# A change to a kernel

A Trainium2 kernel in raw Bass. Each change is traced through the code before it is run; then its result is given, and at the end why.

## The inputs

The reference program's inputs, by name, type and shape:

~~~text
x: float32 [16, 128, 512]
ctx_1024: float32 [16, 128, 256]
fside_BxSx2_0: float32 [16, 128, 2]
L0_xattn_Wq: float32 [512, 512]
L0_xattn_Wkv: float32 [256, 1024]
L0_xattn_Wout: float32 [512, 512]
L0_xattn_bout: float32 [512]
L0_ffn_gate_w: float32 [16, 512]
L0_ffn_bias: float32 [16]
L0_ffn_shared_w1: float32 [352, 512]
L0_ffn_shared_w3: float32 [352, 512]
L0_ffn_shared_w2: float32 [512, 352]
L0_ffn_w1: float32 [16, 352, 512]
L0_ffn_w3: float32 [16, 352, 512]
L0_ffn_w2: float32 [16, 512, 352]
~~~

## The kernel

This version passes the check below. Parts that the changes do not touch are left out, as marked.

~~~python
from contextlib import ExitStack
from math import pi
import concourse.bass as bass
from concourse import mybir
F32 = mybir.dt.float32
F16 = mybir.dt.float16
U32 = mybir.dt.uint32
I32 = mybir.dt.int32
ACT = mybir.ActivationFunctionType
ALU = mybir.AluOpType
AX_X = mybir.AxisListType.X
P = 128
B = 16
DIM, CTX_DIM = 512, 256
KC, KCC = DIM // P, CTX_DIM // P
HEADS, HD = 32, 16
PAIRS = HEADS // 2
STACK = 4 * HD
CH = 4
NCH = HEADS // CH
HALF = HEADS // 2
RING = 4
PLACED = 8
SUB = 2
COUNTED, TABLED = 5, 11
ROT = HD // 2
E, TOPK = 16, 2
INNER = 352
W13 = 2 * INNER
ICH = [(0, P), (P, P), (2 * P, INNER - 2 * P)]
T = B * P
GROUPS = B * TOPK
LEAST = (T * TOPK) // (SUB * P)
TILES = LEAST + E - 1
SUBS = SUB * TILES
SHARED = B // SUB
# ... lines 37 to 55 left out
def build(nc, x, ctxT, pos, wq, wkv, wo, bout, gateT, gbias, s13, s2, e13, e2, out):
    with ExitStack() as stack:
        def sb(name, shape, dt=F32):
            return stack.enter_context(nc.sbuf_tensor(name, shape, dt))
        def ps(name, shape, dt=F32):
            return stack.enter_context(nc.psum_tensor(name, shape, dt))
        def sem(name):
            return stack.enter_context(nc.semaphore(name))
        xn2_dram = nc.dram_tensor("xn2_dram", [T, 2 * DIM], F16, kind="Internal").ap()
        xn2T_dram = nc.dram_tensor("xn2T_dram", [T, 2 * DIM], F16, kind="Internal").ap()
        stream = sb("stream", [P, B, DIM])
# ... lines 67 to 69 left out
        parts = used_twice[:, 8 * DIM:12 * DIM].bitcast(F16).rearrange("p (h k) -> p h k", k=STACK)
# ... lines 71 to 77 left out
        ident16 = sb("ident16", [P, P], F16)
        before = sb("before", [P, P], F16)
        ones16 = sb("ones16", [P, P], F16)
# ... lines 81 to 86 left out
        ctx_sb = sb("ctx_sb", [P, 2, KCC, P])
# ... lines 88 to 92 left out
        rot = sb("rot", [P, 2 * DIM])
        swp = sb("swp", [P, 2 * DIM])
        used_twice_too = sb("used_twice_too", [P, 10 * DIM])
        kT = used_twice_too[:, 4 * DIM:6 * DIM].bitcast(F16).rearrange("p (m t) -> p m t", t=P)
        qT = used_twice_too[:, 8 * DIM:10 * DIM].bitcast(F16).rearrange("p (m t) -> p m t", t=P)
# ... lines 98 to 100 left out
        negmax = sb("negmax", [P, 2, STACK], F16)
        negmaxT = sb("negmaxT", [P, P], F16)
# ... lines 103 to 150 left out
        w13 = sb("w13", [P, 2, KC, W13])
        w2 = sb("w2", [P, 2, len(ICH), DIM])
# ... lines 153 to 159 left out
        def split_in(words):
            at = words.bitcast(F16)
            return (at[:, 0:2 * KC * W13].rearrange("p (a c n) -> p a c n", a=2, c=KC),
                    at[:, 2 * KC * W13:].rearrange("p (a c n) -> p a c n", a=2, c=len(ICH)))
        split = {0: split_in(used_twice_too[:, 0:each]), 1: split_in(used_twice[:, each:2 * each]),
                 "shared": split_in(used_twice[:, 0:each])}
        xe = sb("xe", [P, 2, 2, DIM], F16)
        xeT = sb("xeT", [P, 2, 2, KC, P], F16)
        act_g = sb("act_g", [P, INNER])
        hidden = sb("hidden", [P, len(ICH) * P])
        hiddenT = sb("hiddenT", [P, 2, len(ICH), P], F16)
        xn2_parts = sb("xn2_parts", [P, 2, 2, DIM], F16)
# ... lines 172 to 184 stand in the diff
        p_table = p_v[:, 0:2 * SUBS]
        w_o = sem("w_o"); w_hi = sem("w_hi"); w_lo = sem("w_lo"); ctx_hi = sem("ctx_hi"); ctx_lo = sem("ctx_lo"); w_q = sem("w_q"); w_kv = sem("w_kv"); w_late = sem("w_late"); w_shared = sem("w_shared")
        x_early = sem("x_early"); x_late = sem("x_late"); pos_loaded = sem("pos_loaded")
        ctx_loaded = sem("ctx_loaded")
        cleared = sem("cleared"); ident_ready = sem("ident_ready"); consts = sem("consts"); zeroed = sem("zeroed")
        trig = sem("trig"); sines = sem("sines"); rot_setup = sem("rot_setup"); tables_ready = sem("tables_ready"); w_bout = sem("w_bout");
        ln1_step = sem("ln1_step"); rstd1_ready = sem("rstd1_ready")
        xnT_done = sem("xnT_done"); xnT_hi = sem("xnT_hi"); xnT_lo = sem("xnT_lo")
        q_done = sem("q_done"); k_done = sem("k_done"); v_done = sem("v_done"); v_ready = sem("v_ready")
# ... lines 194 to 203 stand in the diff
        shifted = sem("shifted"); exp_ready = sem("exp_ready")
        pv_done = sem("pv_done"); summed_v_kept = sem("summed_v_kept"); recip_ready = sem("recip_ready")
        spread_done = sem("spread_done"); attn_ready = sem("attn_ready")
# ... lines 207 to 210 left out
        xn2_stored = sem("xn2_stored"); xn2T_stored = sem("xn2T_stored"); gate_done = sem("gate_done"); logits_kept = sem("logits_kept")
# ... lines 212 to 218 left out
        hi13 = sem("hi13"); lo13 = sem("lo13")
        hi2 = sem("hi2"); lo2 = sem("lo2")
        sems = TileSems(sem)
        out_stored = sem("out_stored"); y_added = sem("y_added")
        x_t = x.rearrange("b p d -> p b d")
        block = stack.enter_context(nc.Block())
# ... lines 225 to 234 stand in the diff
            def step(b, par):
                def on(d, part, *args):
                    if isinstance(b, int) and b + d == 0 and part in ahead:
                        return
                    if not isinstance(b, int) or 0 <= b + d < B:
                        part(b + d, (par + d) % 2, *args)
                body(b, on)
            for b in range(first, loop_from):
                step(b, b % 2)
            with eng.Fori(0, loops) as r:
                for u in range(2):
                    step(r * 2 + (loop_from + u), (loop_from + u) % 2)
            for b in range(loop_from + 2 * loops, last + 1):
                step(b, b % 2)
# ... lines 249 to 251 left out
        def pairs(body, eng, ahead=None, halves=False):
            kinds = ["shared"] * SHARED + ["routed"] * TILES + [None] * 2
            parts = [(u,) for u in range(SUB)] if halves else [()]
# ... lines 255 to 288 left out
        def _(sp):
            sp.nop().then_inc(xn2_stored, 16)
            sp.dma_start(stream[:, 0:1, :], x_t[:, 0:1, :]).then_inc(x_early, 16)
            sp.dma_start(wkv_in, wkv.rearrange("(c p) n -> p c n", p=P)).then_inc(w_kv, 16)
            sp.dma_start(ctx_sb[:, 0], ctxT[0].rearrange("(c p) t -> p c t", p=P)).then_inc(ctx_loaded, 16)
            sp.dma_start(wq_in, wq.rearrange("(c p) n -> p c n", p=P)).then_inc(w_q, 16)
            sp.wait_ge(ctx_loaded, 16)
            sp.wait_ge(x_early, 16)
# ... lines 297 to 306 stand in the diff
                sp.wait_ge(xn2_lo, b + 1)
                sp.wait_ge(xn2_stored, b * 16 + 16)
                sp.dma_start(xn2_dram[bass.ds(b * P, P)], xn2_parts[:, par].rearrange("p a d -> p (a d)")).then_inc(xn2_stored, 16)
            def store_xn2T(b, par):
# ... lines 311 to 313 left out
                sp.dma_start(xn2T_dram[bass.ds(b * P, P)], xn2T[:].rearrange("p a c t -> p (a c t)")).then_inc(xn2T_stored, 16)
            def load_ctx(b, half):
                if later(b, 2):
# ... lines 317 to 336 stand in the diff
                new = {"cond": sp.value_load(tile_new[0:1, bass.ds(j - SHARED, 1)], min_val=0, max_val=1)} if kept else {}
                return e, new
            def load_weights(j, par, kept):
                e, new = expert_of(j, kept)
                done = split_no(j - 2) if kept else 1
                sp.wait_ge(lo13, done * KC)
                sp.dma_start(w13[:, par], e13[bass.ds(e, 1)].rearrange("o (c p) n -> p (o c) n", p=P), **new).then_inc(w13_loaded[par], 16)
                sp.wait_ge(lo2, done * len(ICH))
                sp.dma_start(w2[:, par, 0:2, :], e2[bass.ds(e, 1), 0:2 * P].rearrange("o (c p) n -> p (o c) n", p=P), **new).then_inc(w2_loaded[par], 16)
                sp.dma_start(w2[0:ICH[2][1], par, 2, :], e2[bass.ds(e, 1), 2 * P:INNER].rearrange("o p n -> (o p) n"), **new).then_inc(w2_loaded[par], 16)
            FIRST = SHARED // 2
            def ahead(j, par, kinds):
# ... lines 349 to 363 left out
        def _(pe):
            def xn_transpose(b, par):
# ... lines 366 to 370 left out
                for c in range(KC):
                    mm = pe.transpose(p_tr[:, c, :], xn[:, c * P:(c + 1) * P], ident[:])
                mm.then_inc(xnT_done, 1)
            PARTS = [(0, 0), (0, 1), (1, 0)]
            def product(to, rows, w, c, last):
                for r_part, w_part in PARTS:
                    mm = pe.matmul(to, rows[:, r_part, c, :], w[:, w_part, c, :],
                                   start=(c == 0 and r_part + w_part == 0), stop=(c == last and r_part == 1))
                return mm
            def project_q(b, par, c):
# ... lines 381 to 385 left out
                mm = product(p_qk[:], xnT, wq16, c, KC - 1)
                if c == KC - 1:
                    mm.then_inc(q_done, 1)
            def project_k(b, par, c):
# ... lines 390 to 395 left out
                mm = product(p_qk[:], ctx16[:, par], wkv16[:, :, :, 0:DIM], c, KCC - 1)
                if c == KCC - 1:
                    mm.then_inc(k_done, 1)
            def project_v(b, par, c):
                if c == 0:
                    pe.wait_ge(ctx_lo, b + 1)
                    if later(b, 1):
                        pe.wait_ge(v_ready, b)
                    if later(b, 3):
                        pe.wait_ge(ln2_step, b * 5 - 14)
# ... lines 406 to 432 stand in the diff
                        mm = pe.matmul(p_scored(2 * cc + a)[:, n * P:(n + 1) * P], qT[rows, CH * cc + n, :], kT[rows, CH * cc + n, :], start=True, stop=True)
# ... lines 434 to 446 stand in the diff
                        pe.matmul(p_scored(2 * cc + a)[:, n * P:(n + 1) * P], kT[rows, CH * cc + n, :], qT[rows, CH * cc + n, :], start=True, stop=False)
                    for a in range(2):
                        rows, at = slice(a * STACK, (a + 1) * STACK), a * STACK + CH * cc + n
                        mm = pe.matmul(p_scored(2 * cc + a)[:, n * P:(n + 1) * P], ident16[rows, at:at + 1].broadcast_to([STACK, P]), negmaxT[rows, :], start=False, stop=True)
                mm.then_inc(shifted, 1)
            def weigh_values(b, par, i):
# ... lines 453 to 462 left out
                for c in (2 * i, 2 * i + 1):
# ... lines 464 to 466 left out
                    for n in range(CH):
                        mm = pe.matmul(pv_sum[2 * HD * n:2 * HD * (n + 1), :], sum_row[:, c % 4, :], prob[:, c % RING, n * P:(n + 1) * P],
                                       start=False, stop=(c % 4 == 3), skip_group_check=True)
                mm.then_inc(pv_done, 1)
            def spread_recip(b, par, half):
                pe.wait_ge(recip_ready, b * 2 + half + 1)
                for n in range(2):
                    mm = pe.matmul(p_pv[:, n * P:(n + 1) * P], spread_to[:, n, :], recip[:], start=True, stop=True)
                mm.then_inc(spread_done, 1)
            def project_out(b, par, c):
                if c == 0:
                    pe.wait_ge(attnT_lo, b + 1)
                    if not later(b, 1):
                        pe.wait_ge(w_lo, KCC + 2 * KC)
                    last_v = B if isinstance(b, int) and b + 3 > B else b + 3
                    pe.wait_ge(v_ready, last_v)
                    if isinstance(b, int) and b + 3 > B:
                        pe.wait_ge(ln2_step, b * 5 - 4)
                mm = product(p_v[:], attnT, wo16, c, KC - 1)
                if c == KC - 1:
# ... lines 487 to 494 stand in the diff
                    for c in range(KC):
                        mm = pe.transpose(p_xT[:, a, c, :], xn2_parts[:, par, a, c * P:(c + 1) * P], ident16[:])
                mm.then_inc(xn2T_done, 1)
            def gate_logits(b, par):
                pe.wait_ge(xn2T_ready, b + 1)
                if not later(b, 1):
                    pe.wait_ge(gate_parts, 2)
                for c in range(KC):
                    mm = product(p_tr[:, 0, 0:E], xn2T, gate16, c, KC - 1)
                mm.then_inc(gate_done, 1)
# ... lines 505 to 545 stand in the diff
                    for c in range(KC):
                        mm = pe.transpose(p_xT[:, a, c, :], xe[:, u, a, c * P:(c + 1) * P], ident16[:])
                mm.then_inc(sems.xeT_done, 1)
            def rows_by(w, p_out, at, u):
                for c in range(KC):
                    for x_part, w_part in PARTS:
                        mm = pe.matmul(p_out, xeT[:, u, x_part, c, :], w[:, w_part, c, at:at + INNER],
                                       start=(c == 0 and x_part + w_part == 0), stop=(c == KC - 1 and x_part == 1))
                return mm
            def gate(n, u, j, par, kind):
                if kind == "shared":
                    pe.wait_ge(sems.xT_loaded[u], j * 16 + 16)
                else:
                    pe.wait_ge(sems.xeT_ready, n - (B - 1))
                    pe.wait_ge(lo13, split_no(j) * KC)
                rows_by(split["shared" if kind == "shared" else par][0], p_g, 0, u).then_inc(sems.g_done, 1)
            def up(n, u, j, par, kind):
                rows_by(split["shared" if kind == "shared" else par][0], p_u, INNER, u).then_inc(sems.u_done, 1)
            def hidden_transpose(n):
                pe.wait_ge(sems.hidden_ready, n + 1)
                for c in range(len(ICH)):
                    mm = pe.transpose(p_hT[:, c * P:(c + 1) * P], hidden[:, c * P:(c + 1) * P], ident[:])
                mm.then_inc(sems.hT_done, 1)
            def down(n, u, j, par, kind):
# ... lines 570 to 576 left out
                for c, (i, k) in enumerate(ICH):
                    for h_part, w_part in PARTS:
                        mm = pe.matmul(p_y[u][:], hiddenT[0:k, h_part, c, :], w[0:k, w_part, c, :],
                                       start=(c == 0 and h_part + w_part == 0), stop=(c == len(ICH) - 1 and h_part == 1))
                mm.then_inc(sems.y_done, 1)
            def count():
# ... lines 583 to 589 left out
                for g in range(GROUPS):
                    mm = pe.matmul(p_total, ones16[:], mask16[:, g, :], start=(g == 0), stop=(g == GROUPS - 1))
                mm.then_inc(counted, 1)
            def place():
                pe.wait_ge(placed, GROUPS // PLACED + 1)
                for g in range(GROUPS):
                    pe.matmul(p_table, row_is[:, g, :], number_at[:, g].rearrange("p k t -> p (k t)"), start=(g == 0), stop=False)
                    mm = pe.matmul(p_table[:, SUBS:2 * SUBS], row_is[:, g, :], gate_lo_at[:, g, :], start=False, stop=(g == GROUPS - 1))
                mm.then_inc(table_made, 1)
            def pair(j, par, kinds):
                for u in range(SUB):
                    n = j * SUB + u
                    following = (n + 1, 1, j, par, kinds[0]) if u == 0 else (n + 1, 0, j + 1, 1 - par, kinds[1])
# ... lines 603 to 610 stand in the diff
                    down(n, u, j, par, kinds[0])
                    if kinds[0] == "shared" and n == 0:
                        xn2_transpose(B - 1, 1)
                    if kinds[0] == "shared":
                        if n == COUNTED:
# ... lines 616 to 632 stand in the diff
        def _(act):
            def xnT_copy(b, par):
                act.wait_ge(xnT_done, b + 1)
                if later(b, 1):
                    act.wait_ge(q_done, b)
                act.copy(xnT[:, 0], p_tr[:]).then_inc(xnT_hi, 1)
            def v_copy(b, par):
                act.wait_ge(v_done, b + 1)
                if later(b, 2):
                    act.wait_ge(pv_done, b * 4 - 4)
                act.activation(v_part[:, par], p_v[:].rearrange("p (m a d) -> p m a d", a=2, d=HD), ACT.Copy, scale=1 / W_SCALE).then_inc(v_ready, 1)
# ... lines 644 to 668 stand in the diff
                    act.wait_ge(pv_done, b * 4 + (c // 2 - 1))
                act.activation(prob[:, c % RING, :], p_scored(c)[:], ACT.Exp, scale=SCALE).then_inc(exp_ready, 1)
            def summed_v_copy(b, par, half):
                act.wait_ge(pv_done, b * 4 + (2 * half + 2))
                if later(b, 1):
                    act.wait_ge(attn_ready, b * 2 - 1 + half)
                act.copy(summed_v[:, half], p_pv[:, 0:3 * P]).then_inc(summed_v_kept, 1)
# ... lines 676 to 680 left out
            def xn2T_copy(b, par):
                act.wait_ge(xn2T_done, b + 1)
                if later(b, 1):
                    act.wait_ge(gate_done, b)
                    act.wait_ge(xn2T_stored, b * 16)
                act.copy(xn2T[:], p_xT).then_inc(xn2T_ready, 1)
            def xn2_high(b, par):
# ... lines 688 to 693 left out
            def ctx_high(b, par):
# ... lines 695 to 699 left out
            def weights_high(to, rows, chunks, loaded):
                act.wait_ge(loaded, 16)
                for c in range(chunks):
                    act.activation(to[:, 0, c], rows[:, c], ACT.Copy, scale=W_SCALE).then_inc(w_hi, 1)
            def split_shared13():
                act.wait_ge(w_shared, 3 * 16)
                act.wait_ge(q_done, B)
                act.wait_ge(k_done, B)
                act.wait_ge(v_done, B)
# ... lines 709 to 716 stand in the diff
                act.wait_ge(gate_done, b + 1)
                act.activation(logits[:, bass.ds(b, 1), :], p_tr[:, 0:1, 0:E], ACT.Copy, scale=1 / W_SCALE).then_inc(logits_kept, 1)
# ... lines 719 to 724 stand in the diff
            act.activation(cos_t[:].rearrange("p b (r two) -> p b r two", two=2)[:, :, :, 0], turns[:], ACT.Sin).then_inc(sines, 1)
# ... lines 726 to 757 stand in the diff
                    act.activation(gate16[:, 0], gate_sb[:], ACT.Copy, scale=W_SCALE).then_inc(gate_parts, 1)
                if isinstance(b, int) and b == B + 1:
                    split_shared13()
            def xeT_copy(n, u):
                act.wait_ge(sems.xeT_done, n - (B - 1))
                act.wait_ge(sems.u_done, n - 1)
                act.copy(xeT[:, u], p_xT).then_inc(sems.xeT_ready, 1)
            def gate_act(n):
                act.wait_ge(sems.g_done, n + 1)
                if later(n, 1):
# ... lines 768 to 774 stand in the diff
                    act.wait_ge(sems.y_done, n)
                act.copy(hiddenT[:, 0], p_hT.rearrange("p (c t) -> p c t", t=P)).then_inc(sems.hT_hi, 1)
            def w13_high(j, par, c):
                if c == 0:
                    if isinstance(j, int) and j == SHARED:
# ... lines 780 to 782 left out
                act.activation(split[par][0][:, 0, c], w13[:, par, c], ACT.Copy, scale=W_SCALE).then_inc(hi13, 1)
# ... lines 784 to 793 left out
            def scores_of_experts():
                act.wait_ge(logits_kept, B)
                act.activation(score[:], logits[:], ACT.Exp, scale=-1.0).then_inc(gate_exp, 1)
            def pair(j, par, kinds):
                n = j * SUB
                split_next = kinds[1] == "routed"
                hT_high(n)
                if split_next:
                    w13_high(j + 1, 1 - par, 0)
# ... lines 803 to 809 stand in the diff
                    w13_high(j + 1, 1 - par, 3)
                if kinds[1] == "shared":
                    load_rows(n + 2, 0)
                elif kinds[1]:
                    xeT_copy(n + 2, 0)
                if kinds[0] == "shared" and n == 0:
                    xn2T_copy(B - 1, 1)
# ... lines 817 to 833 left out
        def _(dve):
# ... lines 835 to 854 left out
            def ln1_norm(b, par):
# ... lines 856 to 866 left out
            def xnT_low(b, par):
# ... lines 868 to 877 left out
            def turn(rows, at, b, done, turned, kept):
                dve.wait_ge(done, b + 1)
                if later(b, 1):
                    dve.wait_ge(kept, b)
                cos_b = cos_t[:, bass.ds(b, 1), :].broadcast_to([P, HEADS, HD])
                dve.tensor_tensor(rot[:, at:at + DIM].rearrange("p (h d) -> p h d", d=HD), rows.rearrange("p (h d) -> p h d", d=HD), cos_b, ALU.mult).then_inc(turned, 1)
                r4 = rows.rearrange("p (h r two) -> p h r two", two=2, r=ROT)
                s4 = swp[:, at:at + DIM].rearrange("p (h r two) -> p h r two", two=2, r=ROT)
                t4 = sin_t[:, bass.ds(b, 1), :].rearrange("p o (r two) -> p o r two", two=2)
# ... lines 887 to 906 stand in the diff
                    dve.wait_ge(negT_done, b)
                at = CH * (c // 2)
                dve.tensor_reduce(negmax[:, c % 2, at:at + CH], p_scored(c)[:].rearrange("p (h t) -> p h t", t=P),
                                  AX_X, ALU.max, negate=True).then_inc(max_ready, 1)
            def neg_copy(b, par):
# ... lines 912 to 918 stand in the diff
                    dve.wait_ge(spread_done, b * 2 + half)
                dve.reciprocal(recip[:], summed_v[:, half, 2 * P:3 * P]).then_inc(recip_ready, 1)
            def normalise(b, par, half):
                dve.wait_ge(spread_done, b * 2 + half + 1)
                if later(b, 1):
                    dve.wait_ge(attnT_lo, b)
                dve.tensor_tensor(attn[:, half], p_pv[:, 0:2 * P], summed_v[:, half, 0:2 * P], ALU.mult).then_inc(attn_ready, 1)
            def w2_low(to, par, c):
# ... lines 927 to 932 left out
            def split_shared13(chunks):
                dve.wait_ge(w_shared, 3 * 16)
                for c in chunks:
                    dve.wait_ge(hi13, c + 1)
                    w13_low(split["shared"], 0, c)
# ... lines 938 to 948 left out
            half = ROT // 2
# ... lines 950 to 970 left out
            dve.tensor_scalar(cos_p[:, :, :, 1], cos_p[:, :, :, 0], 1 / W_SCALE, None, ALU.mult)
            dve.tensor_scalar(sin_p[:, :, :, 0], sin_p[:, :, :, 1], -1 / W_SCALE, None, ALU.mult).then_inc(tables_ready, 1)
            dve.wait_ge(tables_ready, 1)
            dve.tensor_scalar(cos_p[:, :, :, 0], cos_p[:, :, :, 0], 1 / W_SCALE, None, ALU.mult)
            dve.tensor_scalar(sin_p[:, :, :, 1], sin_p[:, :, :, 1], 1 / W_SCALE, None, ALU.mult).then_inc(tables_ready, 1)
            dve.wait_ge(tables_ready, 2)
            weights_low(wq16, wq_in, KC, KCC)
# ... lines 978 to 1017 stand in the diff
                dve.wait_ge(sems.u_done, n + 1)
                if later(n, 1):
                    dve.wait_ge(sems.hT_done, n)
                dve.tensor_tensor(hidden[:, 0:INNER], p_u, act_g[:], ALU.mult).then_inc(sems.hidden_ready, 1)
            def hT_low(n):
                dve.wait_ge(sems.hT_hi, n + 1)
                dve.tensor_tensor(hiddenT[:, 1], p_hT.rearrange("p (c t) -> p c t", t=P), hiddenT[:, 0], ALU.subtract).then_inc(sems.hT_lo, 1)
# ... lines 1025 to 1075 left out
            def tiles_make():
                dve.wait_ge(counted, 1)
                rows = SUB * P
# ... lines 1079 to 1106 left out
            def gates_of(part):
                to, of = ((number_at[:, :, 1, :], gate_hi), (gate_lo_at, gate_lo))[part]
# ... lines 1109 to 1160 left out
        def _(pool):
# ... lines 1162 to 1164 left out
            def rstd1_make(b, par):
                rstd(ln1_step, b * 4 + 3, rstd1, mv1, rstd1_ready)
            def rstd2_make(b, par):
                rstd(ln2_step, b * 5 + 4, rstd2, mv2, rstd2_ready)
            def ctx_low(b, par):
# ... lines 1170 to 1198 left out
            for n in range(2):
                pool.affine_select(out=spread_to[:, n].rearrange("p (j a d) -> p j a d", a=2, d=HD),
                                   in_=spread_to[:, n].rearrange("p (j a d) -> p j a d", a=2, d=HD), compare_op=ALU.not_equal, fill=1.0,
                                   base=-2 * n, pattern=[[-2 * HD, 4], [-1, 2], [0, HD]], channel_multiplier=1).then_inc(cleared, 1)
            pool.wait_ge(cleared, 22)
            pool.nop().then_inc(consts, 1)
            def row(b):
                return stream[:, bass.ds(b, 1), :].rearrange("p o d -> p (o d)")
            def bias_add(b, par):
                if not later(b, 1):
                    pool.wait_ge(w_bout, 16)
                pool.wait_ge(ln1_step, b * 4 + 4)
# ... lines 1211 to 1232 stand in the diff
            def xn2_low(b, par):
# ... lines 1234 to 1250 stand in the diff
                pool.wait_ge(from_copied, q + 1)
                if later(j, SHARED + 1):
                    pool.wait_ge(sems.xeT_done, (j - SHARED) * SUB + (u - 1))
                pool.tensor_tensor(carrier_pool[:, u:u + 1], minus_half[:], minus_half[:], ALU.mult)
                pool.indirect_dma_start(out=xe[:, u].rearrange("p a d -> p (a d)"), out_offset=None, in_=xn2_dram,
                                        in_offset=bass.IndirectOffsetOnAxis(ap=from_at[:, par, u:u + 1], axis=0)).then_inc(sems.xe_gathered[u], 16)
            def ahead(j, par, kinds, u):
                if kinds[0] == "routed" and kinds[2]:
# ... lines 1259 to 1310 left out
~~~

## The check

Each version is built for the chip and then run in the instruction-level simulator with its race detector on. The run must end, and the outputs must be finite and agree with the reference within bounds. A version can fail by a data race, a semaphore race, a deadlock, NaN or inf, wrong values, a read of memory that it has not written, or a refusal by the build. The simulator fills memory that was never written with NaN and refuses most reads of bytes that still belong to an earlier tile.

## Change 1, to the kernel above

~~~diff
--- before.py
+++ after.py
@@ -172,13 +172,12 @@
         p_tr = ps("p_tr", [P, KC, P])
         p_qk = ps("p_qk", [P, DIM])
         p_v = ps("p_v", [P, DIM])
-        p_st32 = ps("p_st", [P, 512])
-        p_st = p_st32[:].bitcast(F16).rearrange("p (n t) -> p n t", t=P)
-        p_sc = [ps(f"p_sc{n}", [P, CH * P]) for n in range(3)]
+        p_sc = [ps(f"p_sc{n}", [P, CH * P]) for n in range(4)]
         p_pv = ps("p_pv", [P, 512])
         pv_sum = p_pv[:, 2 * P:3 * P]
         p_xT = p_tr[:].rearrange("p c t -> p (c t)").bitcast(F16).rearrange("p (a c t) -> p a c t", a=2, t=P)
-        p_g, p_u, p_hT = p_qk[:, 0:INNER], p_st32[:, 0:INNER], p_pv[:, 0:len(ICH) * P]
+        p_neg = p_xT[:, 0, 0, :]
+        p_g, p_u, p_hT = p_qk[:, 0:INNER], p_sc[3][:, 0:INNER], p_pv[:, 0:len(ICH) * P]
         p_y = p_sc
         p_rank = p_sc[2][:].rearrange("p (g e) -> p g e", e=E)
         p_total = p_v[:, 0:E]
@@ -194,10 +193,9 @@
         turned_q, turned_k = sem("turned_q"), sem("turned_k")
         q_rot, k_rot = sem("q_rot"), sem("k_rot")
         q_hi, k_hi = sem("q_hi"), sem("k_hi")
-        q_lo, k_lo = sem("q_lo"), sem("k_lo")
         q_parts, k_parts = sem("q_parts"), sem("k_parts")
         bias_added = sem("bias_added")
-        stacked = [sem(f"stacked{g}") for g in range(4)]
+        turning = sem("turning")
         qT_ready = [sem(f"qT_ready{g}") for g in range(2)]; kT_ready = [sem(f"kT_ready{g}") for g in range(2)]
         scored = sem("scored"); max_ready = sem("max_ready")
         negT_done = sem("negT_done"); negT_ready = sem("negT_ready")
@@ -225,10 +223,16 @@
         v_part = vpad.rearrange("p b (m a) d -> p b m (a d)", a=2)
         v_part = bass.AP(v_part.tensor, v_part.offset, [v_part.ap[0], [HEADS * 2 * HD, 2], [4 * HD, PAIRS], [3 * HD, 2], [1, HD]])
         attn_rows = attn[:].rearrange("p a n -> p (a n)").rearrange("p (c t) -> p c t", t=P)
+        q_part = parts[:, 0:HEADS].rearrange("p h (t u d) -> p h t u d", t=2, u=2)
+        k_part = parts[:, HEADS:2 * HEADS]
+        k_hi_part = bass.AP(k_part.tensor, k_part.offset, [k_part.ap[0], k_part.ap[1], [3 * HD, 2], [1, HD]])
+        k_lo_part = k_part[:, :, HD:3 * HD].rearrange("p h (t d) -> p h t d", t=2)
+        def twice_each(rows):
+            return rows.rearrange("p (h o d) -> p h o d", o=1, d=HD).broadcast_to([P, HEADS, 2, HD])
         def head(c, n):
             return 2 * CH * (c // 2) + 2 * n + c % 2
         def p_scored(c):
-            return p_sc[1 + c // 2 % 2 if c % 2 else 0]
+            return p_sc[c // 2 % 2 * 2 + c % 2]
         def later(b, n):
             return not isinstance(b, int) or b >= n
         def pipeline(body, eng, first, last, loop_from, loops, ahead=()):
@@ -297,10 +301,6 @@
             sp.dma_start(ctx_sb[:, 1], ctxT[1].rearrange("(c p) t -> p c t", p=P)).then_inc(ctx_loaded, 16)
             sp.dma_start(stream[:, 1:2, :], x_t[:, 1:2, :]).then_inc(x_early, 16)
             sp.dma_start(wo_in, wo.rearrange("(c p) n -> p c n", p=P)).then_inc(w_o, 16)
-            sp.wait_ge(ctx_lo, 1)
-            sp.wait_ge(ctx_loaded, 2 * 16)
-            sp.dma_start(ctx_sb[:, 0], ctxT[2].rearrange("(c p) t -> p c t", p=P)).then_inc(ctx_loaded, 16)
-            sp.dma_start(stream[:, 2:B, :], x_t[:, 2:B, :]).then_inc(x_late, 16)
             sp.dma_start(gate_sb[:], gateT.rearrange("(c p) n -> p c n", p=P)).then_inc(w_late, 16)
             sp.dma_start(gbias_sb[:], gbias.partition_broadcast(P)).then_inc(w_late, 16)
             def store_xn2(b, par):
@@ -317,20 +317,30 @@
                     sp.wait_ge(ctx_lo, b - 1)
                 sp.wait_ge(ctx_loaded, b * 16)
                 sp.dma_start(ctx_sb[:, half], ctxT[bass.ds(b, 1)].rearrange("o (c p) t -> p (o c) t", p=P)).then_inc(ctx_loaded, 16)
+            def turn_parts(b, par, to, ready, parts_ready, at, half):
+                sp.wait_ge(parts_ready, b + 1)
+                if later(b, 1):
+                    sp.wait_ge(shifted, b * (NCH // 2) - (2 - 2 * half))
+                sp.nop().then_inc(turning, 1)
+                heads = slice(at + HALF * half, at + HALF * (half + 1))
+                sp.dma_start_transpose(to[:, 8 * half:8 * half + 8, :], parts[:, heads, :].rearrange("p h k -> p (h k)")).then_inc(ready[half], 16)
+            def turn_q_parts(b, par, half):
+                turn_parts(b, par, qT, qT_ready, q_parts, 0, half)
+            def turn_k_parts(b, par, half):
+                turn_parts(b, par, kT, kT_ready, k_parts, HEADS, half)
             def step(b, on):
-                on(4, load_ctx)
-                on(-1, store_xn2)
-                on(-1, store_xn2T)
+                on(-2, turn_k_parts, 0)
+                on(-2, turn_q_parts, 0)
+                on(-5, store_xn2)
+                on(1, load_ctx)
+                on(-2, turn_k_parts, 1)
+                on(-5, store_xn2T)
+                on(-2, turn_q_parts, 1)
                 if isinstance(b, int) and b == B - 4:
                     sp.wait_ge(xn2T_stored, 2 * 16)
                     for n in range(2):
                         sp.dma_start(xeT[:, n].rearrange("p a c t -> p (a c t)"), xn2T_dram[n * P:(n + 1) * P]).then_inc(sems.xT_loaded[n], 16)
-            load_ctx(3, 1)
-            sp.wait_ge(w_lo, KCC + 2 * KC)
-            sp.dma_start(w13[:, 0], s13.rearrange("(c p) n -> p c n", p=P)).then_inc(w_shared, 16)
-            sp.dma_start(w2[:, 0, 0:2, :], s2[0:2 * P].rearrange("(c p) n -> p c n", p=P)).then_inc(w_shared, 16)
-            sp.dma_start(w2[0:ICH[2][1], 0, 2, :], s2[2 * P:INNER]).then_inc(w_shared, 16)
-            pipeline(step, sp, 0, B, 2, (B - 6) // 2)
+            pipeline(step, sp, 1, B + 4, 5, (B - 6) // 2)
             sp.wait_ge(xn2_stored, B * 16 + 16)
             def expert_of(j, kept):
                 e = sp.value_load(tile_expert_i[0:1, bass.ds(j - SHARED, 1)], min_val=0, max_val=E - 1)
@@ -406,27 +416,14 @@
                 mm = product(p_v[:], ctx16[:, par], wkv16[:, :, :, DIM:2 * DIM], c, KCC - 1)
                 if c == KCC - 1:
                     mm.then_inc(v_done, 1)
-            def stack_transpose(b, par, g):
-                if g % 2:
-                    pe.wait_ge(k_parts, b * 2 + 2)
-                else:
-                    pe.wait_ge(q_parts, b + 1)
-                if g == 1 and later(b, 1):
-                    pe.wait_ge(negT_ready, b)
-                elif g != 1:
-                    pe.wait_ge({0: kT_ready[0], 2: qT_ready[0], 3: qT_ready[1]}[g], b + 1)
-                for n in range(8):
-                    h = g % 2 * HEADS + 2 * (8 * (g // 2) + n)
-                    mm = pe.transpose(p_st[:, n, :], parts[:, h:h + 2, :].rearrange("p h k -> p (h k)"), ident16[:])
-                mm.then_inc(stacked[g], 1)
             def scores(b, par, cc):
                 if cc % 2 == 0:
-                    pe.wait_ge(qT_ready[cc // 2], b + 1)
-                    pe.wait_ge(kT_ready[cc // 2], b + 1)
-                if cc:
-                    pe.wait_ge(max_ready, b * NCH + (2 * cc - 1))
+                    pe.wait_ge(qT_ready[cc // 2], b * 16 + 16)
+                    pe.wait_ge(kT_ready[cc // 2], b * 16 + 16)
+                if cc >= 2:
+                    pe.wait_ge(max_ready, b * NCH + (2 * cc - 2))
                 elif later(b, 1):
-                    pe.wait_ge(exp_ready, b * NCH - 1)
+                    pe.wait_ge(exp_ready, b * NCH + (2 * cc - 2))
                 for n in range(CH):
                     for a in range(2):
                         rows = slice(a * STACK, (a + 1) * STACK)
@@ -434,13 +431,14 @@
                 mm.then_inc(scored, 1)
             def negmax_transpose(b, par):
                 pe.wait_ge(max_ready, b * NCH + NCH)
-                pe.wait_ge(kT_ready[1], b + 1)
-                pe.transpose(p_st[:, 0, :], negmax[:].rearrange("p a h -> p (a h)"), ident16[:]).then_inc(negT_done, 1)
+                last_xn = B if isinstance(b, int) and b + 3 > B else b + 3
+                pe.wait_ge(xnT_lo, last_xn)
+                pe.transpose(p_neg, negmax[:].rearrange("p a h -> p (a h)"), ident16[:]).then_inc(negT_done, 1)
             def shifted_scores(b, par, cc):
                 if cc == 0:
                     pe.wait_ge(negT_ready, b + 1)
-                else:
-                    pe.wait_ge(exp_ready, b * NCH + (2 * cc - 1))
+                elif cc >= 2:
+                    pe.wait_ge(exp_ready, b * NCH + (2 * cc - 2))
                 for n in range(CH):
                     for a in range(2):
                         rows = slice(a * STACK, (a + 1) * STACK)
@@ -487,8 +485,8 @@
                     mm.then_inc(wo_done, 1)
             def xn2_transpose(b, par):
                 pe.wait_ge(xn2_lo, b + 1)
-                last_xn = B if isinstance(b, int) and b + 4 > B else b + 4
-                pe.wait_ge(xnT_lo, last_xn)
+                last_neg = B if isinstance(b, int) and b + 2 > B else b + 2
+                pe.wait_ge(negT_ready, last_neg)
                 if later(b, 1):
                     pe.wait_ge(logits_kept, b)
                 for a in range(2):
@@ -505,41 +503,43 @@
             pe.wait_ge(ident_ready, 1)
             xn_transpose(0, 0)
             def step(b, on):
-                on(-3, spread_recip, 1)
+                on(-4, project_out, 0)
+                on(-4, project_out, 1)
+                on(-1, project_k, 1)
+                on(-3, negmax_transpose)
+                on(-4, project_out, 2)
+                on(-3, shifted_scores, 0)
+                on(-3, shifted_scores, 1)
+                on(-4, project_out, 3)
+                on(-3, weigh_values, 0)
+                on(-3, weigh_values, 1)
+                on(-3, shifted_scores, 2)
+                on(-3, shifted_scores, 3)
                 on(-1, project_q, 0)
-                on(-2, scores, 2)
-                on(-4, xn2_transpose)
+                on(-3, spread_recip, 0)
                 on(-1, project_q, 1)
-                on(-2, scores, 3)
+                on(-2, scores, 0)
+                on(-2, scores, 1)
+                on(-3, weigh_values, 2)
+                on(-3, weigh_values, 3)
                 on(-1, project_q, 2)
                 on(-1, project_q, 3)
-                on(-3, project_out, 0)
-                on(-2, negmax_transpose)
-                on(-3, project_out, 1)
-                on(-2, shifted_scores, 0)
-                on(-3, project_out, 2)
-                on(-3, project_out, 3)
-                on(-2, shifted_scores, 1)
-                on(-2, weigh_values, 0)
-                on(-1, stack_transpose, 1)
-                on(-2, shifted_scores, 2)
-                on(-2, weigh_values, 1)
+                if isinstance(b, int) and b == B + 2:
+                    pe.wait_ge(turned_q, B * 3)
+                    pe.wait_ge(lo13, KC)
+                    gate(0, 0, 0, 0, "shared")
+                on(-4, xn2_transpose)
+                on(-1, project_v, 0)
+                on(-3, spread_recip, 1)
+                on(-2, scores, 2)
+                on(-2, scores, 3)
+                if isinstance(b, int) and b == B + 2:
+                    pe.wait_ge(exp_ready, B * NCH)
+                    up(0, 0, 0, 0, "shared")
+                on(-4, gate_logits)
+                on(-1, project_v, 1)
+                on(0, xn_transpose)
                 on(0, project_k, 0)
-                on(0, project_k, 1)
-                on(-4, gate_logits)
-                on(-1, stack_transpose, 0)
-                on(-2, shifted_scores, 3)
-                on(-2, spread_recip, 0)
-                on(0, xn_transpose)
-                on(-1, stack_transpose, 2)
-                on(-1, scores, 0)
-                on(-2, weigh_values, 2)
-                on(-2, weigh_values, 3)
-                on(0, project_v, 0)
-                on(-1, stack_transpose, 3)
-                on(-1, scores, 1)
-                on(0, project_v, 1)
-            pipeline(step, pe, 0, B + 1, 6, (B - 6) // 2, ahead=[xn_transpose])
             def rows_transpose(n, u, j):
                 pe.wait_ge(sems.xe_gathered[u], (j - (SHARED - 1)) * 16)
                 for a in range(2):
@@ -603,8 +603,8 @@
                     hidden_transpose(n)
                     if following[-1]:
                         gate(*following)
-                        if kinds[0] == "shared" and n < 2:
-                            gate_logits(B - 2 + n, n)
+                        if kinds[0] == "shared" and n == 1:
+                            gate_logits(B - 1, 1)
                         up(*following)
                     if kinds[1] == "routed":
                         rows_transpose(n + 2, u, j + 1)
@@ -616,17 +616,10 @@
                             count()
                         if n == TABLED:
                             place()
-            pe.wait_ge(turned_q, B * 3)
-            pe.wait_ge(lo13, KC)
-            gate(0, 0, 0, 0, "shared")
-            spread_recip(B - 1, 1, 1)
-            pe.wait_ge(negT_ready, B)
-            up(0, 0, 0, 0, "shared")
-            xn2_transpose(B - 2, 0)
+            pipeline(step, pe, 0, B + 2, 6, (B - 6) // 2, ahead=[xn_transpose])
             for c in range(KC):
                 project_out(B - 1, 1, c)
             pe.wait_ge(attn_ready, B * 2)
-            pe.wait_ge(exp_ready, B * NCH)
             pe.wait_ge(lo2, len(ICH))
             pairs(pair, pe)
         @block.scalar
@@ -644,25 +637,15 @@
             def q_high(b, par):
                 act.wait_ge(q_rot, b + 1)
                 if later(b, 1):
-                    act.wait_ge(stacked[0], b)
-                    act.wait_ge(stacked[2], b)
-                act.copy(parts[:, 0:HEADS, 0:HD], rot[:, 0:DIM].rearrange("p (h d) -> p h d", d=HD)).then_inc(q_hi, 1)
+                    act.wait_ge(qT_ready[0], b * 16)
+                    act.wait_ge(qT_ready[1], b * 16)
+                act.copy(q_part[:, :, :, 0, :], twice_each(rot[:, 0:DIM])).then_inc(q_hi, 1)
             def k_high(b, par):
                 act.wait_ge(k_rot, b + 1)
                 if later(b, 1):
-                    act.wait_ge(stacked[1], b)
-                    act.wait_ge(stacked[3], b)
-                act.copy(parts[:, HEADS:2 * HEADS, 0:HD], rot[:, DIM:2 * DIM].rearrange("p (h d) -> p h d", d=HD)).then_inc(k_hi, 1)
-            def qT_copy(b, par, half):
-                act.wait_ge(stacked[2 * half], b + 1)
-                if later(b, 1):
-                    act.wait_ge(shifted, b * (NCH // 2) - (2 - 2 * half))
-                act.copy(qT[:, 8 * half:8 * half + 8, :], p_st[:]).then_inc(qT_ready[half], 1)
-            def kT_copy(b, par):
-                act.wait_ge(stacked[3], b + 1)
-                if later(b, 1):
-                    act.wait_ge(shifted, b * (NCH // 2))
-                act.copy(kT[:, 8:16, :], p_st[:]).then_inc(kT_ready[1], 1)
+                    act.wait_ge(kT_ready[0], b * 16)
+                    act.wait_ge(kT_ready[1], b * 16)
+                act.copy(k_hi_part, twice_each(rot[:, DIM:2 * DIM])).then_inc(k_hi, 1)
             def exp(b, par, c):
                 act.wait_ge(shifted, b * (NCH // 2) + (c // 2 + 1))
                 if later(b, 1) or c >= RING:
@@ -709,8 +692,7 @@
                 for c in range(KC):
                     act.activation(split["shared"][0][:, 0, c], w13[:, 0, c], ACT.Copy, scale=W_SCALE).then_inc(hi13, 1)
             def split_shared2():
-                for g in range(4):
-                    act.wait_ge(stacked[g], B)
+                act.wait_ge(qT_ready[0], B * 16)
                 for c, (i, k) in enumerate(ICH):
                     act.activation(split["shared"][1][0:k, 0, c], w2[0:k, 0, c], ACT.Copy, scale=W_SCALE).then_inc(hi2, 1)
             def keep_logits(b, par):
@@ -719,6 +701,7 @@
             act.dma_start(pos_sb[:], pos).then_inc(pos_loaded, 16)
             weights_high(wkv16, wkv_in, KCC, w_kv)
             ctx_high(0, 0)
+            act.dma_start(stream[:, 2:B, :], x_t[:, 2:B, :]).then_inc(x_late, 16)
             xnT_copy(0, 0)
             act.wait_ge(trig, 4)
             act.activation(sin_t[:].rearrange("p b (r two) -> p b r two", two=2)[:, :, :, 1], angle[:], ACT.Sin).then_inc(sines, 1)
@@ -726,32 +709,34 @@
             weights_high(wq16, wq_in, KC, w_q)
             act.wait_ge(zeroed, 1)
             def step(b, on):
-                on(-5, xn2T_copy)
-                on(0, ctx_high)
-                on(-2, v_copy)
+                on(-1, xnT_copy)
+                on(-2, q_high)
                 on(-3, exp, 0)
                 on(-3, exp, 1)
-                on(-2, q_high)
                 on(-3, exp, 2)
                 on(-3, exp, 3)
+                on(-3, summed_v_copy, 0)
                 on(-3, exp, 4)
-                on(-3, summed_v_copy, 0)
-                on(-5, keep_logits)
                 on(-3, exp, 5)
-                on(-2, qT_copy, 0)
                 on(-3, exp, 6)
                 on(-3, exp, 7)
                 if isinstance(b, int) and b == B + 2:
                     split_shared2()
-                on(-1, xnT_copy)
-                on(-2, qT_copy, 1)
+                on(-4, xn2_high)
                 on(-3, summed_v_copy, 1)
-                on(-4, xn2_high)
                 if isinstance(b, int) and b == B + 2:
                     gate_act(0)
+                on(0, ctx_high)
                 on(-1, k_high)
-                on(-2, kT_copy)
+                on(-4, xn2T_copy)
                 on(-3, attnT_high)
+                on(-4, keep_logits)
+                on(-1, v_copy)
+                if isinstance(b, int) and b == 4:
+                    act.wait_ge(w_lo, KCC + 2 * KC)
+                    act.dma_start(w13[:, 0], s13.rearrange("(c p) n -> p c n", p=P)).then_inc(w_shared, 16)
+                    act.dma_start(w2[:, 0, 0:2, :], s2[0:2 * P].rearrange("(c p) n -> p c n", p=P)).then_inc(w_shared, 16)
+                    act.dma_start(w2[0:ICH[2][1], 0, 2, :], s2[2 * P:INNER]).then_inc(w_shared, 16)
                 if isinstance(b, int) and b == 2:
                     weights_high(wo16, wo_in, KC, w_o)
                     act.wait_ge(w_late, 2 * 16)
@@ -768,7 +753,6 @@
                     act.wait_ge(sems.hidden_ready, n)
                 act.activation(act_g[:], p_g, ACT.Silu, scale=1 / W_SCALE).then_inc(sems.act_ready, 1)
             pipeline(step, act, 0, B + 2, 6, (B - 6) // 2, ahead=[ctx_high, xnT_copy])
-            xn2T_copy(B - 2, 0)
             def hT_high(n):
                 act.wait_ge(sems.hT_done, n + 1)
                 if later(n, 1):
@@ -803,7 +787,6 @@
                     w13_high(j + 1, 1 - par, 1)
                 gate_act(n + 1)
                 if kinds[0] == "shared" and n == 0:
-                    keep_logits(B - 2, 0)
                     xn2_high(B - 1, 1)
                 if split_next:
                     w13_high(j + 1, 1 - par, 2)
@@ -887,20 +870,15 @@
                 for side in range(2):
                     dve.tensor_tensor(s4[:, :, :, side], r4[:, :, :, 1 - side], t4[:, :, :, side].broadcast_to([P, HEADS, ROT]), ALU.mult).then_inc(turned, 1)
             def q_turn(b, par):
-                turn(p_qk[:], 0, b, q_done, turned_q, q_lo)
+                turn(p_qk[:], 0, b, q_done, turned_q, q_parts)
             def k_turn(b, par):
-                turn(p_qk[:], DIM, b, k_done, turned_k, k_lo)
+                turn(p_qk[:], DIM, b, k_done, turned_k, k_parts)
             def q_sum(b, par):
                 dve.wait_ge(turned_q, b * 3 + 3)
                 dve.tensor_tensor(rot[:, 0:DIM], rot[:, 0:DIM], swp[:, 0:DIM], ALU.add).then_inc(q_rot, 1)
             def k_sum(b, par):
                 dve.wait_ge(turned_k, b * 3 + 3)
                 dve.tensor_tensor(rot[:, DIM:2 * DIM], rot[:, DIM:2 * DIM], swp[:, DIM:2 * DIM], ALU.add).then_inc(k_rot, 1)
-            def kT_copy(b, par):
-                dve.wait_ge(stacked[1], b + 1)
-                if later(b, 1):
-                    dve.wait_ge(shifted, b * (NCH // 2) - 2)
-                dve.tensor_copy(kT[:, 0:8, :], p_st[:]).then_inc(kT_ready[0], 1)
             def row_max(b, par, c):
                 dve.wait_ge(scored, b * (NCH // 2) + (c // 2 + 1))
                 if c == 0 and later(b, 1):
@@ -912,7 +890,7 @@
                 dve.wait_ge(negT_done, b + 1)
                 if later(b, 1):
                     dve.wait_ge(shifted, b * (NCH // 2))
-                dve.tensor_copy(negmaxT[:], p_st[:, 0, :]).then_inc(negT_ready, 1)
+                dve.tensor_copy(negmaxT[:], p_neg).then_inc(negT_ready, 1)
             def sums_invert(b, par, half):
                 dve.wait_ge(summed_v_kept, b * 2 + half + 1)
                 if half or later(b, 1):
@@ -978,40 +956,39 @@
             k_turn(0, 0)
             k_sum(0, 0)
             def step(b, on):
-                on(-2, q_turn)
+                on(-3, row_max, 4)
+                on(-3, row_max, 5)
+                on(-3, row_max, 6)
+                on(-3, row_max, 7)
                 on(-2, q_sum)
+                on(-1, xnT_low)
+                on(-3, neg_copy)
+                if isinstance(b, int) and b == B + 2:
+                    split_shared13((0, 1))
                 on(0, ln1_stats)
+                on(-1, k_turn)
                 on(-4, residual)
-                on(-2, kT_copy)
                 on(-4, ln2_stats)
                 if isinstance(b, int) and b == B + 2:
                     split_shared13((2, 3))
+                on(0, ln1_norm)
                 on(-3, sums_invert, 0)
-                on(-1, k_turn)
+                on(-1, k_sum)
                 on(-3, normalise, 0)
                 on(-4, ln2_norm)
                 if isinstance(b, int) and b == B + 2:
                     split_shared2()
-                on(-1, k_sum)
                 on(-2, row_max, 0)
                 on(-2, row_max, 1)
-                on(-1, xnT_low)
+                on(-2, row_max, 2)
+                on(-2, row_max, 3)
                 on(-3, sums_invert, 1)
-                on(-2, row_max, 2)
+                on(-1, q_turn)
                 on(-3, normalise, 1)
-                on(-2, row_max, 3)
-                on(-2, row_max, 4)
-                on(-2, row_max, 5)
-                on(-2, row_max, 6)
-                on(-2, row_max, 7)
-                on(0, ln1_norm)
-                on(-2, neg_copy)
                 if isinstance(b, int) and b == 2:
                     weights_low(wo16, wo_in, KC, KCC + KC)
                     dve.wait_ge(gate_parts, 1)
                     dve.scalar_tensor_tensor(gate16[:, 1], gate_sb[:], W_SCALE, gate16[:, 0], ALU.mult, ALU.subtract).then_inc(gate_parts, 1)
-                if isinstance(b, int) and b == B + 1:
-                    split_shared13((0, 1))
             pipeline(step, dve, 0, B + 2, 6, (B - 6) // 2, ahead=[ln1_stats, ln1_norm, xnT_low, k_turn, k_sum])
             def hidden_make(n):
                 dve.wait_ge(sems.act_ready, n + 1)
@@ -1211,22 +1188,10 @@
                 pool.tensor_tensor(row(b), row(b), bout_sb[:], ALU.add).then_inc(bias_added, 1)
             def q_low(b, par):
                 pool.wait_ge(q_hi, b + 1)
-                pool.tensor_tensor(parts[:, 0:HEADS, HD:2 * HD], rot[:, 0:DIM].rearrange("p (h d) -> p h d", d=HD), parts[:, 0:HEADS, 0:HD],
-                                   ALU.subtract).then_inc(q_lo, 1)
+                pool.tensor_tensor(q_part[:, :, :, 1, :], twice_each(rot[:, 0:DIM]), q_part[:, :, :, 0, :], ALU.subtract).then_inc(q_parts, 1)
             def k_low(b, par):
                 pool.wait_ge(k_hi, b + 1)
-                pool.tensor_tensor(parts[:, HEADS:2 * HEADS, HD:2 * HD], rot[:, DIM:2 * DIM].rearrange("p (h d) -> p h d", d=HD), parts[:, HEADS:2 * HEADS, 0:HD],
-                                   ALU.subtract).then_inc(k_lo, 1)
-            def q_double(b, par):
-                pool.wait_ge(q_lo, b + 1)
-                q = parts[:, 0:HEADS]
-                pool.tensor_tensor(q[:, :, 2 * HD:4 * HD], q[:, :, 0:2 * HD], ones16[:, 0:2 * HD].rearrange("p (o d) -> p o d", o=1).broadcast_to([P, HEADS, 2 * HD]), ALU.mult).then_inc(q_parts, 1)
-            def k_double(b, par):
-                pool.wait_ge(k_lo, b + 1)
-                k = parts[:, HEADS:2 * HEADS]
-                one_of_each = ones16[:, 0:HD].rearrange("p (o d) -> p o d", o=1).broadcast_to([P, HEADS, HD])
-                pool.tensor_tensor(k[:, :, 2 * HD:3 * HD], k[:, :, HD:2 * HD], one_of_each, ALU.mult).then_inc(k_parts, 1)
-                pool.tensor_tensor(k[:, :, 3 * HD:4 * HD], k[:, :, 0:HD], one_of_each, ALU.mult).then_inc(k_parts, 1)
+                pool.tensor_tensor(k_lo_part, twice_each(rot[:, DIM:2 * DIM]), k_hi_part, ALU.subtract).then_inc(k_parts, 1)
             def attnT_low(b, par):
                 pool.wait_ge(attnT_hi, b + 1)
                 pool.tensor_tensor(attnT[:, 1], attn_rows, attnT[:, 0], ALU.subtract).then_inc(attnT_lo, 1)
@@ -1234,17 +1199,15 @@
                 pool.wait_ge(xn2_hi, b + 1)
                 pool.tensor_tensor(xn2_parts[:, par, 1], xn2[:, par], xn2_parts[:, par, 0], ALU.subtract).then_inc(xn2_lo, 1)
             def step(b, on):
-                on(-1, rstd1_make)
-                on(-5, xn2_low)
-                on(-2, k_low)
                 on(-4, attnT_low)
-                on(-2, k_double)
                 on(-2, q_low)
-                on(-2, q_double)
+                on(0, rstd1_make)
+                on(-4, rstd2_make)
+                on(-4, xn2_low)
                 on(-2, bias_add)
                 on(0, ctx_low)
-                on(-4, rstd2_make)
-            pipeline(step, pool, 0, B + 4, 6, (B - 6) // 2, ahead=[rstd1_make, ctx_low])
+                on(-1, k_low)
+            pipeline(step, pool, 0, B + 3, 6, (B - 6) // 2, ahead=[rstd1_make, ctx_low])
             def gather(j, par, u):
                 q = (j - SHARED) * SUB + u
                 pool.tensor_copy(from_at[:, par, u:u + 1], from_rows[:, bass.ds(q, 1)]).then_inc(from_copied, 1)
~~~

### Trace

**1. Hunks in order.**
- PSUM: `p_st` goes, `p_sc` grows to 4 banks, `p_neg` lies in `p_tr`, and `p_u` moves to `p_sc[3]`.
- Semaphores: `q_lo`, `k_lo` and `stacked` go; `turning` comes.
- Views `q_part`, `k_hi_part`, `k_lo_part` and `twice_each` are new, and `p_scored` is remapped.
- SP: the early `ctxT[2]`, `x_late` and `w_shared` loads go. DMA transposes fill `qT` and `kT`. Offsets change, and the pipeline is now `pipeline(step, sp, 1, B + 4, 5, (B - 6) // 2)`.
- PE: `stack_transpose` goes, waits on `scores`, `negmax_transpose`, `shifted_scores` and `xn2_transpose` change, the step is reordered, and the pipeline call moves down.
- ACT: doubled high parts, `qT_copy` and `kT_copy` removed, the `x_late` and shared-weight DMAs arrive.
- DVE: `kT_copy` removed, order changed.
- Pool: the low parts are written doubled, the double steps go, last step is `B + 3`.

**2. PSUM space.** `p_tr` [128,4,128] fp32 is 2 KiB. With `p_qk`, `p_v`, four `p_sc` and `p_pv` that makes 8 banks, exactly what a partition has.

**3. Score banks.** `c // 2 % 2 * 2 + c % 2` gives cc=0: 0,1; cc=1: 2,3; cc=2: 0,1; cc=3: 2,3. With NCH=8, `scores` cc=2 waits for `max_ready` b*8+2 (c=0,1 read) and cc=3 for b*8+4 (c=2,3 read). For the next batch, cc=0 waits for `exp_ready` b*8-2, so the previous c=4,5 are out of banks 0,1; cc=1 waits for b*8. `shifted_scores` 0 and 1 follow `negT_ready`, behind all eight maxima. cc=2 waits for b*8+2 and cc=3 for b*8+4. The banks are free at each write.

**4. `p_neg` in the bank of `p_tr`.** At step b, `negmax_transpose(b-3)` waits for `xnT_lo` ≥ b, so the low copy of xn(b-1), the last reader of `xn_transpose(b-1)`, is over. `neg_copy` reads. Then `xn2_transpose(b-4)` waits for `negT_ready` ≥ b-2, which is `neg_copy(b-3)`. At step 18 that is min(16,16)=16, reachable. The waits inside `xn_transpose` are left out and stay undecided.

**5. Doubled parts.** The q head rows become hi, lo, hi, lo through `t=2, u=2`. The k rows are hi at 0 and at 3*HD, lo at HD..3*HD. The 64-long dot product is hi·hi + lo·lo + hi·lo + lo·hi, the full product. `q_low` waits for `q_hi`, `k_low` for `k_hi`. `turn` waits for `q_parts`/`k_parts` before `rot` is overwritten, which stands in for `q_lo`/`k_lo`.

**6. DMA transposes.** All four issue from SP, so there is one transposing stream, which meets the Trainium skill's DMA warning on concurrent transpose streams. They are 2-byte, SBUF destination, on 128 partitions. Can two fills share `qT_ready[0]` in flight? `q_high(b)` waits for both halves at b*16, and the transpose of b waits for `q_parts` b+1, hence the earlier one has landed. Overwriting `qT` half 0 waits for `shifted` b*4-2, which is cc=0,1 of b-1, the users of chunks 0..7. Half 1 waits for b*4. Closed.

**7. `split_shared2` on ACT.** It now waits only for `qT_ready[0]` = 256. One split is (2\*4\*704 + 2\*3\*512)/2 = 4352 words, and `parts` begins at word 4096. The overlap is 256 words = 512 fp16 = q heads 0..7, all inside the q half 0 transpose. That wait covers the overlap.

**8. SP pipeline trips.** `loops` is 5. Python steps are b = 1,2,3,4. The `Fori` covers 5..14, with b = `r * 2 + (loop_from + u)`, not a Python int. Python steps then cover 15..20. Contexts: b=1 loads ctx(2) into half (1+1)%2=0; b=4 loads ctx(5) into half 1; b=14 loads ctx(15); b=15 skips 16. Stores: b=5 stores 0, b=20 stores 15. Transposes: b=2 turns 0, b=17 turns 15. Part coverage is whole.

**9. Constants tested against b in the steps.** Do all `isinstance(b, int) and b == ...` blocks still meet a Python b?
- ACT runs ints 0..5 and 16..18: `b == 2`, `b == 4`, `b == B + 1`, `b == B + 2` are all met.
- DVE has the same ranges: 2 and 18 are met.
- PE: 18 is met.
- SP: the unchanged line is `if isinstance(b, int) and b == B - 4:`, that is 12. Before, the SP loop covered 2..11 and 12 was the first int after it. Now 12 falls inside 5..14, where b is not an int, and the ints are 1..4 and 15..20.

The block is never emitted. It holds `sp.dma_start(xeT[:, n]..., xn2T_dram[...]).then_inc(sems.xT_loaded[n], 16)` for n=0,1.

**10. Who else raises `xT_loaded`?** At step 18 PE calls `gate(0, 0, 0, 0, "shared")`, with `pe.wait_ge(sems.xT_loaded[u], j * 16 + 16)`, so `xT_loaded[0]` ≥ 16. The other loader seen is `load_rows(n + 2, 0)` in ACT's `pair`, whose body is left out. It is called for tile 2 and later, after ACT's pipeline. That pipeline at b=18 runs `gate_act(0)`, starting `act.wait_ge(sems.g_done, n + 1)`, thus `g_done` ≥ 1, raised only by the gate matmul just blocked. Even if `load_rows` raises this semaphore, ACT cannot reach it. PE waits for `xT_loaded[0]`, ACT waits for PE, and DVE then waits for results of both.

**11. Does another engine rescue it?** SP's code past the pipeline has weight loads that raise `w13_loaded` and `w2_loaded`. Pool's gather raises `xe_gathered`. Neither printed path raises `xT_loaded`.

**12. Remaining moves.** `up(0)` into `p_sc[3]` waits for `exp_ready` B*8, so exp has left the bank. `x_late` now issues from ACT once, on its own semaphore. The shared weights issue at ACT b=4 after `w_lo`, three DMAs to 48, matching `3 * 16`.

**13. Weighing.** Steps 3 to 7 show the reordered score, transpose and parts accesses covered. The dropped SP block is certain on every schedule: the b=12 test sits inside the register loop, the first two shared row loads never issue, and PE stalls at the first shared gate. No race or value fault was found ahead of it. The forecast is a hang.

Verdict before the run: it deadlocks (chance of passing: 4 in 100).

### Result

The version failed with a data race.

~~~text
PsumBankConflict: PSUM bank conflict (core 0): PE WRITE(p_tr) and the earlier Activation READ(p_tr) both use PSUM bank 0, partitions 0-31, and nothing orders them: the earlier instruction is Activation instruction #305 and engine PE is only synchronized with Activation instructions through #304.
Prior Instruction I-5491 : ACT Activation wait:S[gate_done]>=14 out=[dt.float32@logits_set+208:[[256, 128], [1, 16]]] in=[dt.float32@p_tr_set:[[512, 128], [1, 16]], 0, 0.00390625, 0] func=ActivationFunctionType.Copy  update:S[logits_kept]++1
Current Instruction I-2868 :  PE Matmult wait:S[xnT_lo]>=16 out=[dt.float16@p_tr_set:[[1024, 128], [1, 128]]] in=[dt.float16@ident16_set:[[128, 128], [1, 128]], dt.float16@negmax_set:[[128, 128], [1, 128]]] start_tensor_calc=True stop_tensor_calc=True is_transpose=True tile_size=(128, 128) tile_position=(0, 0)  update:S[negT_done]++1
~~~

## Trying a fix

The PE write waits for `xnT_lo` >= 16 and raises `negT_done`: it is `negmax_transpose`. The Activation read waits for `gate_done` >= 14 and raises `logits_kept`: it is `keep_logits(13)`, in step 17. While `xnT_copy(b-1)` exists, its place after the previous step's `keep_logits` on ACT makes `xnT_lo` cover that read. In step 18 `last_xn` is capped at 16, met by step 16's copy, so `negmax_transpose(15)` is unordered with that read. Placing `p_neg` in `p_tr` without a tail wait set this off. It needs `logits_kept` >= 14, `b - 1` for b=15; waiting in `negmax_transpose` guards the write itself, and the same wait for b=14 is harmless. Trace step 9's second fault, SP's `b == B - 4` inside 5..14, also needs a Python step before PE's step 18; `B - 1` is the first.

~~~diff
--- before.py
+++ after.py
@@ -337,5 +337,5 @@
                 on(-5, store_xn2T)
                 on(-2, turn_q_parts, 1)
-                if isinstance(b, int) and b == B - 4:
+                if isinstance(b, int) and b == B - 1:
                     sp.wait_ge(xn2T_stored, 2 * 16)
                     for n in range(2):
@@ -434,4 +434,6 @@
                 last_xn = B if isinstance(b, int) and b + 3 > B else b + 3
                 pe.wait_ge(xnT_lo, last_xn)
+                if isinstance(b, int) and b + 2 >= B:
+                    pe.wait_ge(logits_kept, b - 1)
                 pe.transpose(p_neg, negmax[:].rearrange("p a h -> p (a h)"), ident16[:]).then_inc(negT_done, 1)
             def shifted_scores(b, par, cc):
~~~

The last two negmax transposes wait for `logits_kept` 13 and 14, raised by the previous step's `keep_logits`, whose gate logits PE has already issued, so no cycle forms. SP's step 15 emits both row loads after stores 0 and 1, well before PE needs them at step 18. No memory is added. The main risk is a further tail conflict that the first stop hid, especially behind left-out waits; the printed handoffs to the shared tiles look covered. Chance of passing: 77 in 100.

The patched version passed the check.

The pass shows that the patched version's waits suffice in the simulator; the version was not run on a chip. That `xnT_lo` follows `xnT_copy` in the earlier steps rests on the body of `xnT_low`, which is left out. The patch cures: the wait at b=15 adds the missing edge, the one at b=14 repeats order that `v_ready` 16 already gave, and no part of the change is given up. "`B - 1` is the first" holds only after the loop, since steps 1 to 4 are Python steps too. The SP hunk was not tested alone.

## Why change 1 failed

Two engines on one PSUM bank and quadrant must be ordered, by the check's message and the Trainium skill's PSUM page. Before the change the transpose of `negmax` lay in `p_st`, another bank. That page records wrong reads and an error on a collision; the fp16 write also covers fp32 columns 0 to 63, the 16 logits included. Second rule: a block under `isinstance(b, int) and b == ...` is emitted only if b is a Python int at the step it names, here only outside the register loop.

The trace in hindsight. Step 4 went wrong. It took the last reader of `xn_transpose(b-1)` for the last reader of the bank, and never listed `gate_logits` and `keep_logits`. It ran the cap of `xn2_transpose` at step 18, but not `last_xn` at b=15: its "`xnT_lo` ≥ b" is false in steps 17 and 18, where the wait is for 16. The step order shows `on(-4, gate_logits)` after `on(-3, negmax_transpose)`, and no `xn_transpose` after step 15. Step 13's statement that no race was found ahead of the hang rests on that omission, and its claim that steps 3 to 7 show the transpose accesses covered is false for this bank.

Steps 9 to 11 hold as a separate fault: 12 lies inside the loop 5..14. The race is met first, since `negmax_transpose(15)` precedes `gate(0, 0, 0, 0, "shared")` in step 18. That hang was not run. The patched version avoids it, because `b == B - 1` is 15, the first Python step after the loop.

To carry over. When a PSUM view moves into a bank already shared by several stages, list every reader and writer of that bank, and run the capped waits through the pipeline's last steps, where the stage that used to carry the order no longer runs.
